# A change to a kernel

A Trainium2 kernel in raw Bass. Each change is traced through the code before it is run; then its result is given, and at the end why.

## The inputs

From the reference program:

~~~python
kernel_name = 'mk_macaron_d2_jaxref_r8_159f03'
~~~

The reference program's inputs, by name, type and shape:

~~~text
L0_attn_x: float32 [8, 512, 128]
L0_attn_Wq: float32 [128, 128]
L0_attn_bq: float32 [128]
L0_attn_Wk: float32 [128, 128]
L0_attn_bk: float32 [128]
L0_attn_Wv: float32 [128, 128]
L0_attn_bv: float32 [128]
L0_attn_Wo: float32 [128, 128]
L0_attn_bo: float32 [128]
L0_attn_ln_g: float32 [128]
L0_attn_ln_b: float32 [128]
L0_ffn_Wg: float32 [128, 8]
L0_ffn_W1: float32 [8, 128, 256]
L0_ffn_W2: float32 [8, 256, 128]
L1_attn_W_in1: float32 [644, 128]
L1_attn_A_log: float32 [4]
L1_attn_conv_w: float32 [384, 384, 4]
L1_attn_conv_b: float32 [384]
L1_attn_prelu_a: float32 []
L1_attn_W_in2: float32 [256, 128]
L1_attn_W_in3: float32 [128, 256]
L1_attn_ln_g: float32 [256]
L1_attn_ln_b: float32 [256]
L1_ffn_shared_w1: float32 [512, 128]
L1_ffn_shared_w2: float32 [128, 512]
L1_ffn_experts_w1: float32 [8, 512, 128]
L1_ffn_experts_w2: float32 [8, 128, 512]
L1_ffn_gate_w: float32 [8, 128]
~~~

## The kernel

This version passes the check below. Parts that the changes do not touch are left out, as marked.

~~~python
from contextlib import ExitStack
import numpy as np
import concourse.bass as bass
from concourse import mybir
F32 = mybir.dt.float32
I32 = mybir.dt.int32
ALU = mybir.AluOpType
ACT = mybir.ActivationFunctionType
AX = mybir.AxisListType
P = 128
D = 128
BATCHES, SEQ = 8, 512
TOKENS = BATCHES * SEQ
TILES = TOKENS // P
BT = SEQ // P
E = 8
FA, FB = 256, 512
CAP = TOKENS // E
HEADS = 16
HD = D // HEADS
INNER, STATE, MH = 256, 64, 4
MP = INNER // MH
CH = INNER + 2 * STATE
CC = CH // P
# ... lines 25 to 37 stand in the diff
R_BQ, R_BV, R_BO, R_ALOG, R_END = 0, 128, 256, 384, 388
def wait(eng, semaphore, count):
    if not isinstance(count, int) or count > 0:
        eng.wait_ge(semaphore, count)
def turns(eng, n):
    def run(body):
        body(0)
        if n > 1:
            with eng.Fori(1, n) as i:
                body(i)
    return run
def program(nc, x, consts, ints, vecs, rows, wqkvo, a_wg, a_w1, a_w2, b_wg, b_w1, b_w2, b_sw1, b_sw2,
            m_in1, m_in2, m_in3, m_conv, out, phases=("a0", "attention", "a1", "b0", "mamba", "b1")):
    ctx = ExitStack()
    with ctx:
        def sb(scope, name, shape, dt=F32):
            return scope.enter_context(nc.sbuf_tensor(name, shape, dt))
# ... lines 55 to 58 left out
        def next_phase():
            if len(held) > 2:
                held[-2].close()
            held.append(ctx.enter_context(ExitStack()))
            signals.append([])
        def clear_last_phase(sp):
            nums = sorted(h.num for h in signals[-2])
            while len(signals) > 2 and nums:
# ... lines 67 to 69 left out
                sp.sem_clear(range(nums[0], nums[0] + n))
                nums = nums[n:]
        def pair(name):
            return [sem(f"{name}{q}") for q in range(2)]
        X = sb(ctx, "X", [P, TILES, D])
        stats = sb(ctx, "stats", [P, TILES, 6])
# ... lines 76 to 82 stand in the diff
        w1B, w2B = sb(ctx, "w1B", [P, E, FB]), sb(ctx, "w2B", [P, E, FB // P, D])
        sw1B, sw2B = sb(ctx, "sw1B", [P, FB]), sb(ctx, "sw2B", [P, FB // P, D])
        win1, win2 = sb(ctx, "win1", [P, CH + MH]), sb(ctx, "win2", [P, INNER])
        win3 = sb(ctx, "win3", [P, INNER // P, D])
        wconv = sb(ctx, "wconv", [P, CC, TAPS, CH])
        layer0 = ctx.enter_context(ExitStack())
        wattn = sb(layer0, "wattn", [P, 4, D])
        wgA = sb(layer0, "wgA", [P, E])
        w1A, w2A = sb(layer0, "w1A", [P, E, FA]), sb(layer0, "w2A", [P, E, FA // P, D])
        bank = [ctx.enter_context(nc.psum_tensor(f"bank{i}", [P, 512], F32)) for i in range(8)]
        sorted_x = nc.dram_tensor("sorted_x", [MAX_BLOCKS * P, ROW], F32, kind="Internal").ap()
        token_y = nc.dram_tensor("token_y", [2 * TOKENS + MAX_BLOCKS * P, D], F32, kind="Internal").ap()
        def const(which):
            return table[:, AT[which]:AT[which] + PARTS[which]]
        ident = const("ident")
        def one(ap, i):
            return ap[:, bass.ds(i, 1)]
        class Chain:
            def __init__(self, eng, name):
                self.eng, self.sem, self.base, self.n = eng, sem(name), 0, 0
            def __call__(self, ins):
                self.n += 1
                ins.then_inc(self.sem, 1)
                self.eng.wait_ge(self.sem, self.base + self.n)
            def start(self, base):
                self.base, self.n = base, 0
        def row_norm(v, own, st, rs, sh, width, scope, name):
# ... lines 110 to 119 left out
            own(v.tensor_scalar(seed[:], seed[:], -1.0, float(0x5F3759DF), ALU.mult, ALU.add))
# ... lines 121 to 127 left out
        def normed(v, dst, tile, src):
            return v.tensor_scalar(dst, src, one(rstd, tile), one(shift, tile), ALU.mult, ALU.add)
        scattered = sem("scattered")
        y_stored = [sem(f"y_stored{k}") for k in range(GROUP)]
        done = dict(scattered=0, y_stored=0)
        x_loaded, zeroed, cleared = sem("x_loaded"), sem("zeroed"), sem("cleared")
        tables_loaded, experts_loaded, others_loaded = sem("tables_loaded"), sem("experts_loaded"), sem("others_loaded")
        tables = ((table, consts), (int_table, ints), (wgA, a_wg))
# ... lines 136 to 176 stand in the diff
            TURNS = NB // GROUP
            HALF_BANK = E * TILES
            first = name == "a0"
            scope = ExitStack()
            def s(n):
                return sem(f"{name}_{n}")
            def s2(n):
                return pair(f"{name}_{n}")
# ... lines 185 to 194 stand in the diff
            done["y_stored"] += 16 * TURNS
            if shared:
                sh_up, sh_act, sh_down, sh_added = s("sh_up"), [s(f"sh_act{c}") for c in range(NC)], s2("sh_down"), s2("sh_added")
            blk_loaded = [s(f"blk_loaded{k}") for k in range(GROUP)]
            turned, xT_copied, up, activated = s2("turned"), s2("xT_copied"), s2("up"), s2("activated")
            tagged, down, y_copied = s2("tagged"), s2("down"), s2("y_copied")
            rows_tagged, used, sent = s("rows_tagged"), s("used"), s("sent")
            result_loaded = [s(f"result_loaded{k}") for k in range(SLOTS)]
            with scope:
                xn = t("xn", [P, TILES, ROW])
                xw = [t(f"xw{q}", [P, BT, D]) for q in range(2)]
                xT = [t(f"xT{q}", [P, SEQ]) for q in range(2)]
                gate = [t(f"gate{k}", [P, TILES]) for k in range(choices)]
                pos = [t(f"pos{k}", [P, TILES], I32) for k in range(choices)]
                block_expert = t("block_expert", [P, NB + GROUP], I32)
# ... lines 210 to 217 stand in the diff
                spare = t("spare", [P, NB], I32)
                if shared:
                    xnT = t("xnT", [P, TOKENS])
                    sh = [t(f"sh{q}", [P, NC, SEQ]) for q in range(2)]
                rows_in = [t(f"rows_in{k}", [P, ROW]) for k in range(GROUP)]
                goes_to = [t(f"goes_to{k}", [P, 1], I32) for k in range(GROUP)]
                gate_in = [t(f"gate_in{k}", [P, 1]) for k in range(GROUP)]
                bxT = [t(f"bxT{q}", [P, P]) for q in range(2)]
                bw1 = [t(f"bw1{q}", [P, F]) for q in range(2)]
# ... lines 227 to 232 stand in the diff
                    return ap.unsqueeze(2).broadcast_to([P, E, TILES])
                def over_experts(ap):
                    return ap.rearrange("p e t -> p t e")
                def flat(ap):
                    return ap.rearrange("p e t -> p (e t)")
                def routing(b):
                    return bank[b][:, 0:HALF_BANK].rearrange("p (e t) -> p e t", e=E)
# ... lines 240 to 244 left out
                with nc.Block() as block:
                    @block.tensor
                    def _(pe):
                        if first:
                            pe.wait_ge(tables_loaded, 16 * len(tables))
                        @turns(pe, BATCHES // 2)
                        def _(i):
                            for q in range(2):
                                pe.wait_ge(normed_rows[q], i + 1)
                                wait(pe, columns_copied[q], i)
                                for k in range(BT):
                                    last = pe.transpose(bank[q][:, k * P:(k + 1) * P], xw[q][:, k, :], ident)
                                last.then_inc(columns[q], 1)
                            for q in range(2):
                                pe.wait_ge(columns_copied[q], i + 1)
                                for k in range(BT):
                                    last = pe.matmul(logits[:, :, bass.ds(8 * i + BT * q + k, 1)], xT[q][:, k * P:(k + 1) * P],
                                                     wg[:], start=True, stop=True)
                                last.then_inc(logits_done[q], 1)
                        if choices == 1:
                            pe.wait_ge(prob_ready, 1)
                            for half in range(2):
# ... lines 267 to 277 stand in the diff
                            pe.matmul(flat(sum_tile), const("ones"), flat(pick[:]), start=True, stop=True)
                            pe.matmul(flat(sum_above), const("ones"), flat(work[:]), start=True, stop=True).then_inc(ties_summed, 1)
                        pe.wait_ge(picked, 1)
                        pe.matmul(flat(sum_before), const("before"), flat(work[:]), start=True, stop=True)
                        pe.matmul(flat(sum_tile), const("ones"), flat(work[:]), start=True, stop=True).then_inc(picks_summed, 1)
                        if shared:
                            pe.wait_ge(pos_ready, choices)
                            for q in range(2):
                                pe.wait_ge(all_columns[q], BATCHES // 2)
                            @turns(pe, BATCHES // 2)
                            def _(i):
                                for q in range(2):
                                    for c in range(NC):
                                        wait(pe, sh_act[c], 2 * i + q)
                                        pe.matmul(bank[c][:], sw1B[:, c * P:(c + 1) * P], xnT[:, bass.ds((2 * i + q) * SEQ, SEQ)],
                                                  start=True, stop=True).then_inc(sh_up, 1)
                                for q in range(2):
                                    pe.wait_ge(sh_act[NC - 1], 2 * i + q + 1)
                                    wait(pe, sh_added[q], i)
                                    for k in range(BT):
                                        for c in range(NC):
                                            last = pe.matmul(bank[6 + q][:, k * P:(k + 1) * P], sh[q][:, c, k * P:(k + 1) * P],
                                                             sw2B[:, c, :], start=(c == 0), stop=(c == NC - 1))
                                    last.then_inc(sh_down[q], 1)
                            for q in range(2):
                                pe.wait_ge(sh_added[q], BATCHES // 2)
                        def turn_rows(i, k):
# ... lines 305 to 307 left out
                            pe.transpose(bank[q][:, 0:P], rows_in[k][:, 0:D], ident).then_inc(turned[q], 1)
# ... lines 309 to 333 left out
                        if first:
                            pe.wait_ge(experts_loaded, 16 * len(experts))
# ... lines 336 to 340 left out
                        def _(i):
                            turn(i, False)
                        turn(TURNS - 1, True)
                    @block.scalar
                    def _(act):
                        @turns(act, BATCHES // 2)
                        def _(i):
                            for q in range(2):
                                act.wait_ge(columns[q], i + 1)
                                wait(act, logits_done[q], i)
# ... lines 351 to 356 stand in the diff
                        if shared:
                            @turns(act, BATCHES // 2)
                            def _(i):
                                for q in range(2):
                                    wait(act, sh_down[q], i)
                                    for c in range(NC):
                                        act.wait_ge(sh_up, 2 * NC * i + NC * q + c + 1)
                                        act.activation(sh[q][:, c, :], bank[c][:], func).then_inc(sh_act[c], 1)
# ... lines 365 to 369 left out
                        def copy_y(i, k):
# ... lines 371 to 373 left out
                            act.activation(y[k][:], bank[6 + q][:, 0:D], ACT.Copy, scale=gate_in[k][:]).then_inc(y_copied[q], 1)
# ... lines 375 to 381 left out
                        def _(i):
                            turn(i, False)
                        turn(TURNS - 1, True)
                    @block.vector
                    def _(v):
                        own = Chain(v, f"{name}_route")
                        row_norm(v, own, stats[:], rstd[:], shift[:], D, scope, name)
                        @turns(v, BATCHES // 2)
                        def _(i):
# ... lines 391 to 396 stand in the diff
                                last.then_inc(normed_rows[q], 1)
                            if shared:
                                for q in range(2):
                                    v.wait_ge(columns_copied[q], i + 1)
                                    v.tensor_copy(xnT[:, bass.ds((2 * i + q) * SEQ, SEQ)], xT[q][:]).then_inc(all_columns[q], 1)
                        for q in range(2):
                            v.wait_ge(logits_done[q], BATCHES // 2)
                        if first:
                            v.wait_ge(tables_loaded, 16 * len(tables))
                            v.wait_ge(experts_loaded, 16 * len(experts))
                        prefer = const("prefer").rearrange("p (e t) -> p e t", e=E)
                        def first_of_best(dst, value, top):
                            own(v.tensor_tensor(dst, value, per_token(top), ALU.is_equal))
                            own(v.tensor_tensor(dst, dst, prefer, ALU.mult))
                            own(v.tensor_reduce(other[:], over_experts(dst), AX.X, ALU.max))
                            own(v.tensor_tensor(dst, dst, per_token(other[:]), ALU.is_equal))
                        if choices == 1:
                            own(v.tensor_reduce(best[:], over_experts(logits), AX.X, ALU.max))
                            v.tensor_tensor(work[:], logits, per_token(best[:]), ALU.subtract).then_inc(centred, 1)
                            v.wait_ge(exped, 1)
# ... lines 417 to 439 stand in the diff
                            v.tensor_tensor(pick[:], score[:], per_expert(small[0][:]), ALU.is_equal).then_inc(ties_ready, 1)
                            v.wait_ge(ties_summed, 1)
                            own(v.tensor_reduce(small[1][:], sum_above, AX.X, ALU.add))
                            own(v.tensor_scalar(small[1][:], small[1][:], -1.0, float(CAP), ALU.mult, ALU.add))
                            own(v.tensor_tensor_scan(flat(pick2[:]), const("restart"), flat(sum_tile), 0.0, ALU.mult, ALU.add))
# ... lines 445 to 449 left out
                            own(v.tensor_reduce(best[:], over_experts(pick2[:]), AX.X, ALU.max))
# ... lines 451 to 496 left out
                        row_no = const("row_no")[:, 0:NB]
# ... lines 498 to 511 left out
                            def _(i):
                                for q in range(2):
                                    v.wait_ge(sh_down[q], i + 1)
                                    part = X[:, bass.ds((2 * i + q) * BT, BT), :].rearrange("p t d -> p (t d)")
                                    v.scalar_tensor_tensor(part, bank[6 + q][:], 0.5, part, ALU.mult, ALU.add).then_inc(sh_added[q], 1)
# ... lines 517 to 536 left out
                        def _(i):
                            turn(i, False)
                        turn(TURNS - 1, True)
                        if shared:
                            for q in range(2):
                                v.wait_ge(sh_added[q], BATCHES // 2)
                        @turns(v, choices * BATCHES // SLOTS)
                        def _(i):
                            for k in range(SLOTS):
                                b = (SLOTS // choices) * i + k // choices
                                part = X[:, bass.ds(BT * b, BT), :]
                                v.wait_ge(result_loaded[k], 16 * (i + 1))
                                v.tensor_tensor(part, part, got[k][:], ALU.add).then_inc(used, 1)
                                v.wait_ge(used, SLOTS * i + k + 1)
                                for n in range(BT):
                                    if k % choices == choices - 1 and not final:
                                        v.bn_stats(one(stats, BT * b + n), one(X, BT * b + n))
# ... lines 554 to 559 stand in the diff
                            for k in range(GROUP):
                                q, n = parity(i, k)
                                wait(sp, tagged[q], n + 1 - GROUP // 2)
                                sp.dma_start(rows_in[k][:], sorted_x[bass.ds((GROUP * i + k) * P, P), :]).then_inc(blk_loaded[k], 16)
                        for k in range(GROUP):
                            sp.wait_ge(y_stored[k], 16 * TURNS + stored0)
                        if first:
                            sp.wait_ge(others_loaded, 16 * len(others))
                        def send(b):
                            sp.dma_start(out[bass.ds(SEQ * b, SEQ), :].rearrange("(t p) d -> p t d", p=P),
                                         X[:, bass.ds(BT * b, BT), :]).then_inc(sent, 16)
                        for n in range(choices * BATCHES):
                            if n >= SLOTS:
                                sp.wait_ge(used, n - SLOTS + 1)
                            b, c = n // choices, n % choices
                            sp.dma_start(got[n % SLOTS][:], token_y[c * TOKENS + b * SEQ:c * TOKENS + (b + 1) * SEQ, :]
                                         .rearrange("(t p) d -> p t d", p=P)).then_inc(result_loaded[n % SLOTS], 16)
                        if final:
                            @turns(sp, BATCHES)
                            def _(b):
                                sp.wait_ge(used, choices * (b + 1))
                                send(b)
                            sp.wait_ge(sent, 16 * BATCHES)
                    @block.gpsimd
                    def _(pool):
                        @turns(pool, BATCHES // 2)
# ... lines 586 to 601 stand in the diff
                            for tile in range(TILES):
                                pool.indirect_dma_start(sorted_x, bass.IndirectOffsetOnAxis(ap=pos[k][:, tile:tile + 1], axis=0),
                                                        xn[:, tile, :], None).then_inc(scattered, 16)
                        for i in range(TURNS):
                            for k in range(GROUP):
                                q, n = parity(i, k)
                                pool.wait_ge(y_copied[q], n + 1)
                                pool.indirect_dma_start(token_y, bass.IndirectOffsetOnAxis(ap=goes_to[k][:], axis=0), y[k][:], None) \
                                    .then_inc(y_stored[k], 16)
        def attention():
            scope = ExitStack()
            def s2(n):
                return pair(f"attn_{n}")
            def t(n, shape, dt=F32):
                return sb(scope, f"attn_{n}", shape, dt)
            normed_rows, columns, columns_copied = s2("normed_rows"), s2("columns"), s2("columns_copied")
# ... lines 618 to 623 left out
            with scope:
# ... lines 625 to 627 left out
                xw, xT = [t(f"xw{p}", [P, BT, D]) for p in range(2)], [t(f"xT{p}", [P, SEQ]) for p in range(2)]
# ... lines 629 to 645 left out
                with nc.Block() as block:
                    @block.sync
                    def _(sp):
                        clear_last_phase(sp)
                    @block.tensor
                    def _(pe):
# ... lines 652 to 693 left out
                        def _(i):
                            for p in range(2):
                                project(i, p)
                            for p in range(2):
                                attend(i, p)
                        for p in range(2):
                            pe.wait_ge(kept[p], BATCHES // 2)
                        @turns(pe, BATCHES // 2)
                        def _(i):
                            for p in range(2):
                                pe.wait_ge(again[p], i + 1)
                                wait(pe, affine[p], i)
                                for k in range(BT):
                                    last = pe.transpose(bank[p][:, k * P:(k + 1) * P], xw[p][:, k, :], ident)
                                last.then_inc(turned[p], 1)
                            for p in range(2):
                                pe.wait_ge(affine[p], i + 1)
                                wait(pe, added[p], i)
                                for k in range(BT):
                                    last = pe.matmul(bank[2 + p][:, k * P:(k + 1) * P], xT[p][:, k * P:(k + 1) * P], wo, start=True, stop=True)
                                last.then_inc(projected[p], 1)
                    @block.scalar
                    def _(act):
                        def project(i, p):
                            act.wait_ge(columns[p], i + 1)
                            wait(act, v_done[p], i)
                            act.activation(xT[p][:], bank[0][:], ACT.Copy).then_inc(columns_copied[p], 1)
                            act.wait_ge(k_max[p], i + 1)
                            wait(act, k_turned[p], i)
                            act.activation(kx[p][:], bank[1][:], ACT.Exp, bias=kbias[p][:], accum_out=ksum[p][:]).then_inc(k_exped[p], 1)
                            act.wait_ge(q_centred[p], i + 1)
                            act.activation(qx[p][:], qx[p][:], ACT.Exp).then_inc(q_exped[p], 1)
                        def attend(i, p):
                            act.wait_ge(k_turned[p], i + 1)
                            wait(act, state_done[p], i)
                            act.activation(kxT[p][:], bank[4][:], ACT.Copy).then_inc(k_copied[p], 1)
                            act.wait_ge(q_turned[p], i + 1)
                            wait(act, mixed[p], i)
                            act.activation(qxT[p][:], bank[6][:], ACT.Copy).then_inc(q_copied[p], 1)
                        @turns(act, BATCHES // 2)
                        def _(i):
                            for p in range(2):
                                project(i, p)
                            for p in range(2):
                                attend(i, p)
                        @turns(act, BATCHES // 2)
                        def _(i):
                            for p in range(2):
                                act.wait_ge(turned[p], i + 1)
                                wait(act, projected[p], i)
                                act.activation(xT[p][:], bank[p][:], ACT.Identity, scale=vec[:, V_LNG:V_LNG + 1],
                                               bias=vec[:, V_LNB:V_LNB + 1]).then_inc(affine[p], 1)
                    @block.vector
                    def _(v):
# ... lines 748 to 777 left out
                        def attend(i, p):
# ... lines 779 to 786 left out
                            for k in range(BT):
                                tile = 2 * BT * i + BT * p + k
                                v.bn_stats(one(mix_stats, tile), one(mix, tile)).then_inc(measured, 1)
                        @turns(v, BATCHES // 2)
                        def _(i):
                            for p in range(2):
                                project(i, p)
                            for p in range(2):
                                attend(i, p)
# ... lines 796 to 815 left out
        def mamba():
            scope = ExitStack()
            def s(n):
                return sem(f"mamba_{n}")
            def s2(n):
                return pair(f"mamba_{n}")
            def t(n, shape, dt=F32):
                return sb(scope, f"mamba_{n}", shape, dt)
            normed_rows, columns, columns_copied, all_columns = s2("normed_rows"), s2("columns"), s2("columns_copied"), s2("all_columns")
# ... lines 825 to 835 left out
            with scope:
# ... lines 837 to 849 left out
                with ExitStack() as inner_scope, nc.Block() as block:
                    xw = [sb(inner_scope, f"mamba_xw{p}", [P, BT, D]) for p in range(2)]
# ... lines 852 to 854 left out
                    def _(sp):
                        clear_last_phase(sp)
                    @block.tensor
                    def _(pe):
# ... lines 859 to 878 left out
                        pe.wait_ge(u_ready[1], BATCHES // 2)
                        pe.matmul(bank[7][:, 0:TILES * MH], const("upto"), rates[:], start=True, stop=True).then_inc(cs_done, 1)
                        pe.wait_ge(cs_ready, 1)
                        pe.matmul(bank[5][:, 0:TILES * MH], const("last_row"), cs[:], start=True, stop=True).then_inc(last_done, 1)
                    @block.scalar
                    def _(act):
                        @turns(act, BATCHES // 2)
                        def _(i):
                            for p in range(2):
                                act.wait_ge(columns[p], i + 1)
                                wait(act, u_done[p], i)
                                wait(act, all_columns[p], i)
                                act.activation(xT[p][:], bank[p][:], ACT.Copy).then_inc(columns_copied[p], 1)
                            for p in range(2):
                                act.wait_ge(u_done[p], i + 1)
                                for k in range(2):
                                    last = act.activation(u[:, bass.ds((2 * i + p) * BT + 2 * k, 2), :].rearrange("p t d -> p (t d)"),
                                                          bank[2 + 2 * p + k][:], ACT.Gelu)
                                last.then_inc(u_ready[p], 1)
# ... lines 898 to 907 left out
                    def _(v):
# ... lines 909 to 911 left out
                        def _(i):
                            for p in range(2):
                                wait(v, columns[p], i)
                                for k in range(BT):
                                    tile = 2 * BT * i + BT * p + k
                                    last = normed(v, xw[p][:, k, :], tile, one(X, tile))
                                last.then_inc(normed_rows[p], 1)
                            for p in range(2):
                                v.wait_ge(columns_copied[p], i + 1)
                                v.tensor_copy(xT_all[:, bass.ds((2 * i + p) * SEQ, SEQ)], xT[p][:]).then_inc(all_columns[p], 1)
                        for p in range(2):
                            v.wait_ge(dt_done[p], BATCHES // 2)
# ... lines 924 to 941 left out
                        v.scalar_tensor_tensor(by_head, ln.rearrange("p (t h) -> p t h", h=MH), -1.0,
                                               expA[:].unsqueeze(1).broadcast_to([P, TILES, MH]), ALU.mult, ALU.mult).then_inc(rates_ready, 1)
# ... lines 944 to 948 left out
                with ExitStack() as inner_scope, nc.Block() as block:
# ... lines 950 to 968 left out
                    def _(pe):
                        def stage(conv, scan):
# ... lines 971 to 990 left out
                            def turn(c):
# ... lines 992 to 995 left out
                                for k in range(BT):
                                    src = xconv[:, c, k * P:(k + 1) * P] if c < 2 else bcT[p][:, k * P:(k + 1) * P]
# ... lines 998 to 1048 left out
                    def _(act):
                        def stage(conv, scan):
# ... lines 1051 to 1058 left out
                            if conv:
                                for c in range(CC):
                                    act.wait_ge(in_done, CC * j + c + 1)
                                    wait(act, conv_done, CC * j)
                                    act.activation(padded[:, c, TAPS - 1:], bank[c % 2][:], ACT.Copy).then_inc(in_copied, 1)
# ... lines 1064 to 1073 left out
                    def _(v):
                        loop = Chain(v, "mamba_scan")
                        per_scan = 3 * (BT - 1)
                        def stage(conv, scan):
# ... lines 1078 to 1124 left out
                            def finish(c):
# ... lines 1126 to 1134 left out
                                v.bn_stats(one(u_stats, tile), one(u, tile)).then_inc(u_measured, 1)
# ... lines 1136 to 1144 left out
                            if scan:
                                wait(v, seg_done, BT * g)
                                v.tensor_copy(cs_now[:], cs[:, bass.ds(g * BT * MH, BT * MH)]).then_inc(cs_here, 1)
# ... lines 1148 to 1166 left out
                with ExitStack() as inner_scope, nc.Block() as block:
# ... lines 1168 to 1189 left out
                    def _(act):
                        @turns(act, BATCHES // 2)
                        def _(i):
                            for p in range(2):
                                act.wait_ge(turned[p], i + 1)
                                wait(act, projected[p], i)
                                for c in range(2):
                                    last = act.activation(yT[p][:, c, :], bank[2 * p + c][:], ACT.Identity, scale=vec[:, V_MG + c:V_MG + c + 1],
                                                          bias=vec[:, V_MB + c:V_MB + c + 1])
                                last.then_inc(affine[p], 1)
                    @block.vector
                    def _(v):
# ... lines 1202 to 1204 left out
                        def _(i):
                            for p in range(2):
                                wait(v, turned[p], i)
                                for k in range(BT):
                                    tile = 2 * BT * i + BT * p + k
                                    last = v.tensor_scalar(yw[p][:, k, :], one(u, tile), one(out_rstd, tile), one(out_shift, tile), ALU.mult, ALU.add)
                                last.then_inc(again[p], 1)
                            for p in range(2):
                                v.wait_ge(projected[p], i + 1)
                                part = X[:, bass.ds((2 * i + p) * BT, BT), :]
                                v.tensor_tensor(part, part, tiles(bank[4 + p][:]), ALU.add).then_inc(added[p], 1)
                                v.wait_ge(added[p], i + 1)
                                for k in range(BT):
                                    tile = 2 * BT * i + BT * p + k
                                    v.bn_stats(one(stats, tile), one(X, tile))
        a = (FA, 1, ACT.Gelu, wgA, w1A, w2A, False, False)
        b = (FB, 2, ACT.Silu, wgB, w1B, w2B, True)
        for phase in phases:
            next_phase()
            if phase[0] == "a" and phase != "attention":
                moe(phase, *a)
# ... lines 1226 to 1234 stand in the diff
            with nc.Block() as block:
                @block.sync
# ... lines 1237 to 1242 stand in the diff
    part = dict(
        ident=k == m, before=k < m, upto=k <= m, ones=k >= 0 * m, same_expert=k % E == m % E,
        last_row=(k == P - 1) & (m >= 0), head_mask=k // HD == m // HD,
        causal=np.where(m >= k, 0.0, NEG),
# ... lines 1247 to 1252 stand in the diff
    g = {k: np.asarray(v) for k, v in inp.items()}
    c = np.ascontiguousarray
    rep = lambda v: np.broadcast_to(v, (P, v.shape[-1]))
# ... lines 1256 to 1262 stand in the diff
                                  g["L1_attn_ln_g"].reshape(2, P).T, g["L1_attn_ln_b"].reshape(2, P).T], axis=1)),
        "rows": c(np.concatenate([rep(g["L0_attn_bq"]), rep(g["L0_attn_bv"]), rep(g["L0_attn_bo"]), rep(g["L1_attn_A_log"])], axis=1)),
        "wqkvo": c(np.stack([g["L0_attn_W" + n].T for n in "qkvo"], axis=1)),
        "a_wg": g["L0_ffn_Wg"],
        "a_w1": c(g["L0_ffn_W1"].transpose(1, 0, 2)),
        "a_w2": c(g["L0_ffn_W2"].reshape(E, FA // P, P, D).transpose(2, 0, 1, 3)),
        "b_wg": c(g["L1_ffn_gate_w"].T),
        "b_w1": c(g["L1_ffn_experts_w1"].transpose(2, 0, 1)),
        "b_w2": c(g["L1_ffn_experts_w2"].transpose(0, 2, 1).reshape(E, FB // P, P, D).transpose(2, 0, 1, 3)),
# ... lines 1272 to 1288 left out
~~~

## The check

Each version is built for the chip and then run in the instruction-level simulator with its race detector on. The run must end, and the outputs must be finite and agree with the reference within bounds. A version can fail by a data race, a semaphore race, a deadlock, NaN or inf, wrong values, a read of memory that it has not written, or a refusal by the build. The simulator fills memory that was never written with NaN and refuses most reads of bytes that still belong to an earlier tile.

## Change 1, to the kernel above

~~~diff
--- before.py
+++ after.py
@@ -25,13 +25,15 @@
 TAPS = 4
 EPS = 1e-5
 NEG = -3e38
-BITS = 30
+STEPS = 15
+UNROLL = 3
+DIGITS = 3 * (STEPS + 1)
 GROUP = 8
 MAX_BLOCKS = 2 * TILES + E
 SLOTS = 8
 ROW = D + 2
 PARTS = dict(ident=P, before=P, upto=P, ones=P, same_expert=P, last_row=P, head_mask=P, causal=P,
-             prefer=E * TILES, restart=E * TILES, row_no=MAX_BLOCKS)
+             prefer=E * TILES, restart=E * TILES, row_no=MAX_BLOCKS, digits=DIGITS)
 AT = {k: sum(list(PARTS.values())[:i]) for i, k in enumerate(PARTS)}
 CONST_COLS = sum(PARTS.values())
 V_BK, V_LNG, V_LNB, V_CONVB, V_PRELU, V_MG, V_MB, V_END = 0, 1, 2, 3, 6, 7, 9, 11
@@ -76,7 +78,7 @@
         rstd = sb(ctx, "rstd", [P, TILES])
         shift = sb(ctx, "shift", [P, TILES])
         table = sb(ctx, "table", [P, CONST_COLS])
-        int_table = sb(ctx, "int_table", [P, BITS + 2 * TILES], I32)
+        int_table = sb(ctx, "int_table", [P, DIGITS + 2 * TILES], I32)
         vec = sb(ctx, "vec", [P, V_END])
         row = sb(ctx, "row", [P, R_END])
         wgB = sb(ctx, "wgB", [P, E])
@@ -136,41 +138,42 @@
         experts = ((w1A, a_w1), (w2A, a_w2))
         others = ((vec, vecs), (row, rows), (wattn, wqkvo), (wgB, b_wg), (w1B, b_w1), (w2B, b_w2), (sw1B, b_sw1), (sw2B, b_sw2),
                   (win1, m_in1), (win2, m_in2), (win3, m_in3), (wconv, m_conv))
-        with ExitStack() as scope:
-            zeros = sb(scope, "zeros", [P, MAX_BLOCKS // 4, ROW])
-            with nc.Block(no_gpsimd_drain=True) as block:
-                @block.sync
-                def _(sp):
-                    sp.dma_start(X[:], x.rearrange("(t p) d -> p t d", p=P)).then_inc(x_loaded, 16)
-                    for dst, src in others:
-                        sp.dma_start(dst[:], src).then_inc(others_loaded, 16)
-                @block.scalar
-                def _(act):
-                    for dst, src in tables:
-                        act.dma_start(dst[:], src).then_inc(tables_loaded, 16)
-                    for dst, src in experts:
-                        act.dma_start(dst[:], src).then_inc(experts_loaded, 16)
-                @block.gpsimd
-                def _(pool):
-                    nc.gpsimd.memset(zeros[:], 0.0).then_inc(zeroed, 1)
-                    pool.wait_ge(zeroed, 1)
+        zeros = sb(layer0, "zeros", [P, MAX_BLOCKS // 4, ROW])
+        with nc.Block(no_gpsimd_drain=True) as block:
+            @block.sync
+            def _(sp):
+                sp.dma_start(X[:], x.rearrange("(t p) d -> p t d", p=P)).then_inc(x_loaded, 16)
+            @block.scalar
+            def _(act):
+                for dst, src in tables:
+                    act.dma_start(dst[:], src).then_inc(tables_loaded, 16)
+                for dst, src in experts:
+                    act.dma_start(dst[:], src).then_inc(experts_loaded, 16)
+            @block.gpsimd
+            def _(pool):
+                nc.gpsimd.memset(zeros[:], 0.0).then_inc(zeroed, 1)
+                pool.wait_ge(zeroed, 1)
+                for k in range(4):
+                    pool.dma_start(sorted_x.rearrange("(k p t) d -> k p t d", k=4, p=P)[k], zeros[:]) \
+                        .then_inc(cleared, 16)
+            @block.vector
+            def _(v):
+                v.wait_ge(x_loaded, 16)
+                with v.Fori(0, TILES // 4) as i:
                     for k in range(4):
-                        pool.dma_start(sorted_x.rearrange("(k p t) d -> k p t d", k=4, p=P)[k], zeros[:]) \
-                            .then_inc(cleared, 16)
-                    pool.wait_ge(cleared, 16 * 4)
-                @block.vector
-                def _(v):
-                    v.wait_ge(x_loaded, 16)
-                    with v.Fori(0, TILES // 4) as i:
-                        for k in range(4):
-                            v.bn_stats(one(stats, 4 * i + k), one(X, 4 * i + k))
+                        v.bn_stats(one(stats, 4 * i + k), one(X, 4 * i + k))
+        def load_others(sp):
+            for dst, src in others:
+                sp.dma_start(dst[:], src).then_inc(others_loaded, 16)
         if phases[0] != "a0":
             with nc.Block() as block:
                 @block.sync
                 def _(sp):
                     sp.wait_ge(tables_loaded, 16 * len(tables))
                     sp.wait_ge(experts_loaded, 16 * len(experts))
+                    load_others(sp)
                     sp.wait_ge(others_loaded, 16 * len(others))
+                    sp.wait_ge(cleared, 16 * 4)
         def moe(name, F, choices, func, wg, w1, w2, shared, final):
             NC = F // P
             NB = choices * TILES + E
@@ -185,10 +188,11 @@
             def t(n, shape, dt=F32):
                 return sb(scope, f"{name}_{n}", shape, dt)
             normed_rows, columns, columns_copied, logits_done = s2("normed_rows"), s2("columns"), s2("columns_copied"), s2("logits_done")
-            rows_kept, all_columns = s2("rows_kept"), s2("all_columns")
+            rows_kept, more_rows_kept, all_columns = s2("rows_kept"), s2("more_rows_kept"), s2("all_columns")
             centred, exped, prob_ready, prob_turned = s("centred"), s("exped"), s("prob_ready"), s("prob_turned")
             counted, summed, thr_ready, thr_spread = s("counted"), s("summed"), s("thr_ready"), s("thr_spread")
             ties_ready, ties_summed, picked, picks_summed = s("ties_ready"), s("ties_summed"), s("picked"), s("picks_summed")
+            digit = s("digit")
             pos_ready, experts_known = s("pos_ready"), s("experts_known")
             scattered0, stored0 = done["scattered"], done["y_stored"]
             done["scattered"] += 16 * TILES * choices
@@ -210,8 +214,9 @@
                 score, work, pick, pick2 = (t(n, [P, E, TILES]) for n in ("score", "work", "pick", "pick2"))
                 best, other = t("best", [P, TILES]), t("other", [P, TILES])
                 by_tile = t("by_tile", [P, TILES, E])
-                prob_rows, hits = t("prob_rows", [P, 2 * P]), t("hits", [P, 2 * P])
-                thr, cand, count = t("thr", [P, 1]), t("cand", [P, 1]), t("count", [P, 1])
+                prob_rows, hits = t("prob_rows", [P, 2 * P]), t("hits", [P, 3, 2 * P])
+                thr, cand, ahead, best_digit = (t(n, [P, w], I32) for n, w in (("thr", 1), ("cand", 3), ("ahead", 3), ("best_digit", 1)))
+                count, digit_of, threshold = t("count", [P, 3]), t("digit_of", [P, 3]), t("threshold", [P, 1])
                 small = [t(f"small{k}", [P, E]) for k in range(4)]
                 small_i = t("small_i", [P, E], I32)
                 begun, begun_by, ended_by = t("begun", [P, NB, E]), t("begun_by", [P, NB]), t("ended_by", [P, NB])
@@ -227,6 +232,8 @@
                 hT = [t(f"hT{q}", [P, F]) for q in range(2)]
                 y = [t(f"y{k}", [P, D]) for k in range(GROUP)]
                 got = [t(f"got{k}", [P, BT, D]) for k in range(SLOTS)]
+                def digits(step):
+                    return int_table[:, bass.ds(3 * step, 3)]
                 def per_token(ap):
                     return ap.unsqueeze(1).broadcast_to([P, E, TILES])
                 def per_expert(ap):
@@ -267,11 +274,12 @@
                                 last = pe.transpose(bank[0][:, half * P:(half + 1) * P],
                                                     by_tile[:, 16 * half:16 * half + 16, :].rearrange("p t e -> p (t e)"), ident)
                             last.then_inc(prob_turned, 1)
-                            with pe.Fori(0, BITS) as i:
-                                pe.wait_ge(counted, i + 1)
-                                pe.matmul(bank[1][:, 0:1], const("same_expert"), count[:], start=True, stop=True).then_inc(summed, 1)
+                            with pe.Fori(0, STEPS // UNROLL) as i:
+                                for u in range(UNROLL):
+                                    pe.wait_ge(counted, UNROLL * i + u + 1)
+                                    pe.matmul(bank[1][:, 0:3], const("same_expert"), count[:], start=True, stop=True).then_inc(summed, 1)
                             pe.wait_ge(thr_ready, 1)
-                            pe.matmul(bank[1][:, 0:E], thr[:].to_broadcast([P, P]), ident[:, 0:E], start=True, stop=True) \
+                            pe.matmul(bank[1][:, 0:E], threshold[:].to_broadcast([P, P]), ident[:, 0:E], start=True, stop=True) \
                                 .then_inc(thr_spread, 1)
                             pe.wait_ge(ties_ready, 2)
                             pe.matmul(flat(sum_before), const("before"), flat(pick[:]), start=True, stop=True)
@@ -351,6 +359,8 @@
                                 if shared:
                                     wait(act, all_columns[q], i)
                                 act.activation(xT[q][:], bank[q][:], ACT.Copy).then_inc(columns_copied[q], 1)
+                                act.activation(xn[:, bass.ds((2 * i + q) * BT + BT // 2, BT // 2), 0:D], xw[q][:, BT // 2:BT, :], ACT.Copy) \
+                                    .then_inc(more_rows_kept[q], 1)
                         act.wait_ge(centred, 1)
                         e = flat(work[:]) if choices == 1 else other[:]
                         act.activation(e, e, ACT.Exp).then_inc(exped, 1)
@@ -391,6 +401,7 @@
                             for q in range(2):
                                 wait(v, columns[q], i)
                                 wait(v, rows_kept[q], i)
+                                wait(v, more_rows_kept[q], i)
                                 for k in range(BT):
                                     tile = 8 * i + BT * q + k
                                     last = normed(v, xw[q][:, k, :], tile, one(X, tile))
@@ -417,23 +428,29 @@
                             own(v.tensor_reduce(best[:], over_experts(work[:]), AX.X, ALU.add))
                             own(v.reciprocal(best[:], best[:]))
                             own(v.tensor_tensor(score[:], work[:], per_token(best[:]), ALU.mult))
-                            own(v.memset(thr[:], 0.0))
-                            own(v.tensor_scalar(cand[:].bitcast(I32), thr[:].bitcast(I32), 1 << (BITS - 1), None, ALU.bitwise_or))
+                            own(v.memset(thr[:], 0))
+                            own(v.tensor_copy(cand[:], digits(0)))
                             v.tensor_copy(by_tile[:], over_experts(score[:])).then_inc(prob_ready, 1)
                             v.wait_ge(prob_turned, 1)
                             own(v.tensor_copy(prob_rows[:], bank[0][:, 0:2 * P]))
-                            steps = 3
-                            bit = Chain(v, f"{name}_bit")
-                            with v.Fori(0, BITS) as i:
-                                bit.start(steps * i)
-                                v.tensor_scalar(hits[:], prob_rows[:], cand[:], None, ALU.is_ge, ALU.add, accum_out=count[:]) \
-                                    .then_inc(counted, 1)
-                                v.wait_ge(summed, i + 1)
-                                bit(v.scalar_tensor_tensor(cand[:], bank[1][:, 0:1], float(CAP), cand[:], ALU.is_ge, ALU.mult))
-                                bit(v.tensor_tensor(thr[:], thr[:], cand[:], ALU.max))
-                                bit(v.tensor_tensor(cand[:].bitcast(I32), thr[:].bitcast(I32), one(int_table, i), ALU.bitwise_or))
-                                assert bit.n == steps
-                            v.tensor_copy(count[:], thr[:]).then_inc(thr_ready, 1)
+                            with v.Fori(0, STEPS // UNROLL) as i:
+                                for u in range(UNROLL):
+                                    step = UNROLL * i + u
+                                    for c in range(3):
+                                        last = v.tensor_scalar(hits[:, c, :], prob_rows[:], cand[:, c:c + 1].bitcast(F32), None, ALU.is_ge, ALU.add,
+                                                               accum_out=count[:, c:c + 1])
+                                    last.then_inc(counted, 1)
+                                    v.tensor_tensor(ahead[:], thr[:].to_broadcast([P, 3]), digits(step + 1), ALU.bitwise_or).then_inc(digit, 1)
+                                    v.wait_ge(summed, step + 1)
+                                    v.scalar_tensor_tensor(digit_of[:], bank[1][:, 0:3], float(CAP), const("digits")[:, bass.ds(3 * step, 3)],
+                                                           ALU.is_ge, ALU.mult).then_inc(digit, 1)
+                                    v.wait_ge(digit, 5 * step + 2)
+                                    v.tensor_reduce(best_digit[:], digit_of[:], AX.X, ALU.max).then_inc(digit, 1)
+                                    v.wait_ge(digit, 5 * step + 3)
+                                    v.tensor_tensor(cand[:], ahead[:], best_digit[:].to_broadcast([P, 3]), ALU.bitwise_or).then_inc(digit, 1)
+                                    v.tensor_tensor(thr[:], thr[:], best_digit[:], ALU.bitwise_or).then_inc(digit, 1)
+                                    v.wait_ge(digit, 5 * step + 5)
+                            v.tensor_copy(threshold[:], thr[:].bitcast(F32)).then_inc(thr_ready, 1)
                             v.wait_ge(thr_spread, 1)
                             own(v.tensor_copy(small[0][:], bank[1][:, 0:E]))
                             v.tensor_tensor(work[:], score[:], per_expert(small[0][:]), ALU.is_gt).then_inc(ties_ready, 1)
@@ -554,6 +571,8 @@
                     @block.sync
                     def _(sp):
                         clear_last_phase(sp)
+                        if first:
+                            load_others(sp)
                         sp.wait_ge(scattered, 16 * TILES * choices + scattered0)
                         @turns(sp, TURNS)
                         def _(i):
@@ -586,16 +605,18 @@
                         def _(i):
                             for q in range(2):
                                 pool.wait_ge(normed_rows[q], i + 1)
-                                pool.tensor_copy(xn[:, bass.ds((2 * i + q) * BT, BT), 0:D], xw[q][:]).then_inc(rows_kept[q], 1)
+                                pool.tensor_copy(xn[:, bass.ds((2 * i + q) * BT, BT // 2), 0:D], xw[q][:, 0:BT // 2, :]).then_inc(rows_kept[q], 1)
                         for q in range(2):
                             pool.wait_ge(rows_kept[q], BATCHES // 2)
+                            pool.wait_ge(more_rows_kept[q], BATCHES // 2)
                         if first:
                             pool.wait_ge(tables_loaded, 16 * len(tables))
+                            pool.wait_ge(cleared, 16 * 4)
                         for k in range(choices):
                             pool.wait_ge(pos_ready, k + 1)
                             if k > 0:
                                 pool.wait_ge(scattered, 16 * TILES * k + scattered0)
-                            ids = int_table[:, BITS + k * TILES:BITS + (k + 1) * TILES]
+                            ids = int_table[:, DIGITS + k * TILES:DIGITS + (k + 1) * TILES]
                             pool.tensor_copy(xn[:, :, D].bitcast(I32), ids).then_inc(rows_tagged, 1)
                             pool.tensor_copy(xn[:, :, D + 1], gate[k][:]).then_inc(rows_tagged, 1)
                             pool.wait_ge(rows_tagged, 2 * (k + 1))
@@ -1226,9 +1247,9 @@
             elif phase == "attention":
                 attention()
             elif phase == "mamba":
-                layer0.close()
                 mamba()
             else:
+                layer0.close()
                 moe(phase, *b, phase == "b1")
         if phases[-1] != "b1":
             dumped = sem("dumped")
@@ -1237,6 +1258,8 @@
                 def _(sp):
                     sp.dma_start(out.rearrange("(t p) d -> p t d", p=P), X[:]).then_inc(dumped, 16)
                     sp.wait_ge(dumped, 16)
+def digits():
+    return np.array([c << 2 * (STEPS - 1 - step) for step in range(STEPS) for c in (1, 2, 3)] + [0] * 3)
 def constants():
     k, m = np.arange(P)[:, None], np.arange(P)[None, :]
     e_t = np.arange(E * TILES)
@@ -1247,6 +1270,7 @@
         prefer=np.broadcast_to(E - e_t // TILES, (P, E * TILES)),
         restart=np.broadcast_to(e_t % TILES != 0, (P, E * TILES)),
         row_no=P * np.arange(MAX_BLOCKS)[None, :] + k,
+        digits=np.broadcast_to(digits(), (P, DIGITS)),
     )
     return np.concatenate([part[n].astype(np.float32) for n in PARTS], axis=1)
 def layouts(inp):
@@ -1256,7 +1280,7 @@
     return {
         "x": c(g["L0_attn_x"].reshape(TOKENS, D)),
         "consts": constants(),
-        "ints": c(np.concatenate([np.broadcast_to([1 << b for b in range(BITS - 2, -1, -1)] + [0], (P, BITS)),
+        "ints": c(np.concatenate([np.broadcast_to(digits(), (P, DIGITS)),
                                   P * np.arange(2 * TILES)[None, :] + np.arange(P)[:, None]], axis=1).astype(np.int32)),
         "vecs": c(np.concatenate([g["L0_attn_bk"][:, None], g["L0_attn_ln_g"][:, None], g["L0_attn_ln_b"][:, None],
                                   g["L1_attn_conv_b"].reshape(CC, P).T, np.broadcast_to(g["L1_attn_prelu_a"], (P, 1)),
~~~

### Trace

1. Hunks in order.
   - Constants: BITS goes; STEPS=15, UNROLL=3, DIGITS=48. A `digits` part joins the end of `PARTS`, and `int_table` becomes [P, 48+64].
   - Setup: `zeros` moves to `layer0`; the pool's wait on `cleared` and the loads of `others` leave the setup block. `load_others` is new, and the path for phases that do not begin with a0 gains a call of it and a wait on `cleared`.
   - moe semaphores: `more_rows_kept` pair and `digit`; the `bit` chain goes.
   - moe tiles: `hits` [P,3,256], I32 `thr`, `cand`, `ahead`, `best_digit`, F32 `count`, `digit_of`, `threshold`.
   - PE: 5 trips of 3 matmuls into `bank[1][:, 0:3]`.
   - Scalar: copies half of `xw[q]` to `xn`. Vector: waits on that, and has a new threshold search.
   - Sync: `load_others` in a0. Pool: half copy, extra waits, `ids` offset.
   - `layer0.close()` moves to the b phases. Host: `digits()` feeds both tables.

2. Host digits. The list is `c << 2 * (STEPS - 1 - step)`: step 0 gives 1, 2, 3 shifted by 28, step 14 gives 1, 2, 3, then three zeros. The length is 45+3=48, equal to DIGITS. Each value has two significant bits, so float32 holds it exactly (3<<28 = 805306368). The steps cover bits 29 to 0, as the old 30 bits did. Inside `moe` the name `digits(step)` shadows the module function; `constants()` and `layouts` use the module one. `ids` starts at DIGITS, matching the concatenation.

3. Does the radix-4 search compute the same threshold? At step s, `cand` holds thr|1, 2 or 3 digits. Each `tensor_scalar` counts probabilities at or above it, and `same_expert` sums by expert. `digit_of` is digit or 0 by count >= CAP, and counts fall as candidates rise, so the max is the largest passing digit. `ahead` = thr | digits(s+1), and `cand` = ahead | best_digit, which equals new thr | next digits. At s=14, `digits(15)` reads columns 45 to 47, zeros, inside the table. Bit patterns stay below 2^30, so none is NaN or inf. Same threshold.

4. Dtypes. `memset(thr[:], 0)` writes int 0. `tensor_copy(cand[:], digits(0))` is I32 to I32; even through fp32 its values are exact. `digit_of` is F32, and `tensor_reduce(best_digit[:], ...)` converts F32 to I32 on a max of exact integers. The OR instructions take I32 inputs and output, and the Trainium skill's vector state page says bit operations in raw mode are exact on the lane. The scalar is `cand[:, c:c+1].bitcast(F32)`, a [P,1] pointer. `scalar_tensor_tensor` has one PSUM tensor input and one SBUF input, which is allowed. A builder complaint over F32-to-I32 max is not shown by any line; max does not accumulate rounding.

5. Semaphore `digit`. Five increments per step, all from vector: ahead, digit_of, best_digit, cand, thr. Step 0 waits 2, 3, 5; step 7 (i=2, u=1) waits 37, 38, 40 from a base of 35; step 14 waits 72, 73, 75. The wait for 2 covers ahead and digit_of before the reduce. The wait for 3 covers best_digit before cand and thr. The wait for 5 covers both before the next step's scalar reads and the next `ahead`. No value is reachable by another set of increments, since one engine posts them in order.

6. Is `count` ordered for PE? Only the third `tensor_scalar` increments `counted`. The three write distinct columns and distinct `hits` slots, and the Trainium skill's PSUM page calls the VectorE queue strict FIFO; the increment follows the last one's completion. Overwriting `count` in the next step comes after `wait_ge(summed, step + 1)`, so PE has read it. PE waits `counted` 1..15 over 5*3 trips. Its next write of bank 1 follows the next `counted`, itself behind `wait_ge(digit, 5 * step + 5)`, so the vector read of bank 1 has finished. No bank conflict.

7. Does `threshold` reach PE written? `v.tensor_copy(threshold[:], thr[:].bitcast(F32)).then_inc(thr_ready, 1)` follows the wait for 75, and PE waits `thr_ready` 1 before using `threshold[:].to_broadcast`. Its output column n is thr of partition n, where expert is n mod 8. That closes.

8. Row copies. Scalar reads `xw[q][:, 2:4, :]` after `columns[q]` i+1, which PE posts after waiting `normed_rows[q]`; the data is written. The target tiles are 8i+4q+2 and +3, columns 0 to 127. Pool takes 8i+4q and +1. For i=0,q=0: scalar 2,3, pool 0,1; for i=3,q=1: scalar 30,31, pool 28,29. Coverage is full and disjoint.
   Before rewriting `xw[q]`, vector waits `columns`, `rows_kept` and `more_rows_kept` at i. Trip 0 needs no wait. The scatter reads `xn` after pool waits `more_rows_kept[q]` for 4, which equals the trips. Tags go to columns 128 and 129 only.

9. Could that new wait make a cycle? Vector trip i, q=0 needs scalar trip i-1, q=0. That needs `columns[0]` i, `logits_done[0]` i-1 and, when shared, `all_columns[0]` i-1, all from work of earlier vector trips. With shared, vector trip i-1 waits `columns_copied[1]` i, which scalar posts without anything of vector trip i. No cycle.

10. The removed wait on `cleared`. Zero writes may run past the setup block. The first conflicting writes are the indirect scatters, and pool has `wait_ge(cleared, 16 * 4)` under `first` before them; four DMAs of 16 make 64. Other readers of `sorted_x` wait `scattered`. The source `zeros` stays allocated until `layer0.close()`, well after that wait, so it is not reused under the DMA. The other start path also waits 64.

11. The moved loads. In a0, sync issues `others`, then waits `16 * len(others)` before the block ends. a0 uses `wgA, w1A, w2A`, with shared False, so nothing there reads `vec`, `row` or B weights. Attention comes in a later block. `tables_loaded` is still awaited by PE, vector and pool, so `digits` in both tables is present before use.

12. Early close of `layer0`. Order is a0, attention, a1, b0, mamba, b1. Its tensors (`wattn`, `wgA`, `w1A`, `w2A`, `zeros`) are last used in a1 or before. Closing again at b1 finds an empty stack. b0 may reuse those bytes after a1's block, whose final stores and loads are awaited by sync and vector.

13. Space. `zeros` adds 18*130*4 = 9360 bytes through a1, and `hits` adds 2048. The old b0 carried 18464 bytes of layer0 plus `xnT` 16384 and `sh` 16384 that the a phases lack, and its weights are wider, so a0 and a1 sit below that size. b0 itself shrinks. Attention's total cannot be formed from the printed lines. Semaphores grow by a couple per moe, and their total is likewise unprinted.

14. Weighing. No fault was found. The riskiest new access is scalar's write of half of `xn` with its read of `xw`; it is closed by `wait(v, more_rows_kept[q], i)` and by pool's wait for `BATCHES // 2`. Remaining doubt lies in an unprinted builder check on the I32 max output and in attention's space. The forecast is a pass.

Verdict before the run: it passes the check (chance of passing: 83 in 100).

### Result

The version passed the check.

## Why change 1 passed

A near version failed with a data race:

~~~text
RaceCondition: Single-core race (core 0)
WRITE(a0_hits) without proper synchronization with prior op WRITE(a0_hits) which is DVE instruction #92, but this WRITE is only synchronized with DVE instructions through #91.
Prior Instruction I-1348 : DVE TensorScalarPtr out=[dt.float32@a0_hits_set:[[256, 128], [1, 256]], dt.float32@a0_count_set:[[3, 128], [1, 1]]] in=[dt.float32@a0_prob_rows_set:[[256, 128], [1, 256]], dt.float32@a0_cand_set:[[3, 128], [1, 1]]] op0=AluOpType.is_ge reverse0=False op1=AluOpType.add reverse1=False apply_transpose=False is_tensor_scalar_addr=False is_scalar_tensor_tensor=False is_tensor_tensor_scan=False negate_second_output=False 
[cut]
~~~

From that version to this one:

~~~diff
--- before.py
+++ after.py
@@ -215,5 +215,5 @@
                 best, other = t("best", [P, TILES]), t("other", [P, TILES])
                 by_tile = t("by_tile", [P, TILES, E])
-                prob_rows, hits = t("prob_rows", [P, 2 * P]), t("hits", [P, 2 * P])
+                prob_rows, hits = t("prob_rows", [P, 2 * P]), t("hits", [P, 3, 2 * P])
                 thr, cand, ahead, best_digit = (t(n, [P, w], I32) for n, w in (("thr", 1), ("cand", 3), ("ahead", 3), ("best_digit", 1)))
                 count, digit_of, threshold = t("count", [P, 3]), t("digit_of", [P, 3]), t("threshold", [P, 1])
@@ -438,5 +438,5 @@
                                     step = UNROLL * i + u
                                     for c in range(3):
-                                        last = v.tensor_scalar(hits[:], prob_rows[:], cand[:, c:c + 1].bitcast(F32), None, ALU.is_ge, ALU.add,
+                                        last = v.tensor_scalar(hits[:, c, :], prob_rows[:], cand[:, c:c + 1].bitcast(F32), None, ALU.is_ge, ALU.add,
                                                                accum_out=count[:, c:c + 1])
                                     last.then_inc(counted, 1)
~~~

The fragile place is the loop `for c in range(3)`: three `v.tensor_scalar` run back to back on the vector engine with no wait between them, and only the third carries `.then_inc(counted, 1)`. This is safe in the checker because each writes its own bytes: `hits[:, c, :]` in `t("hits", [P, 3, 2 * P])`, and its own column of `count`.

The near version wrote all of `hits[:]`, [P, 256], in all three. Its message is a WRITE of `a0_hits` against a prior WRITE of `a0_hits`, prior being DVE instruction #92 while the new one is synchronized only through #91. The prior instruction printed is a `TensorScalarPtr` with output `a0_hits` and an accumulator in `a0_count`, so the pair is likely two neighbours of that loop. The rule comes from the message: two writes of the same bytes by two instructions on the vector engine need a wait or an explicit drain between them, and queue order is not counted.

Across steps the same slot is rewritten only after `v.wait_ge(summed, step + 1)`. PE posts that after the third instruction's `counted`, and `v.wait_ge(digit, 5 * step + 5)` follows. No printed line reads `hits`, so the race concerned scratch output. Whether the chip would show harm from it is not run.

The trace in hindsight. Step 6 decided it: it noted that the three instructions "write distinct columns and distinct `hits` slots", the very difference from the near version. Its counts hold: 15 `counted`, and in step 5 five `digit` increments per step, ending at 75. Step 14 named the `xn` copy as riskiest, while the near version failed on `hits`. Steps 4, 13 and 14 left doubts over the I32 max output and attention's space, which the printed lines could not close; the build's acceptance settles both. Step 13 rested in part on left-out lines and said so.

To carry over. When one vector instruction is unrolled into several with no wait between them, check that every output, an unread elementwise output beside `accum_out` included, has its own bytes, and that a wait precedes the next trip's rewrite.
